# A change to a kernel

A Trainium2 kernel in raw Bass. Each change is traced through the code before it is run; then its result is given, and at the end why.

## The inputs

From the reference program:

~~~python
kernel_name = 'mk_flamingo_gated_d1_seqx_r4_c88f54'
~~~

The reference program's inputs, by name, type and shape:

~~~text
x: float32 [32, 112, 256]
ctx_1024: float32 [32, 375, 256]
g_xattn: float32 [1]
g_ffn: float32 [1]
L0_xattn_Wq: float32 [256, 256]
L0_xattn_bq: float32 [256]
L0_xattn_Wk: float32 [256, 256]
L0_xattn_bk: float32 [256]
L0_xattn_Wv: float32 [256, 256]
L0_xattn_bv: float32 [256]
L0_xattn_Wo: float32 [256, 256]
L0_xattn_bo: float32 [256]
L0_xattn_w1: float32 [64, 3]
L0_xattn_b1: float32 [64]
L0_xattn_w2: float32 [64, 64]
L0_xattn_b2: float32 [64]
L0_xattn_w3: float32 [1, 64]
L0_xattn_b3: float32 [1]
L0_ffn_w_gate: float32 [1024, 256]
L0_ffn_w_up: float32 [1024, 256]
L0_ffn_w_down: float32 [256, 1024]
~~~

## The kernel

This version passes the check below. Parts that the changes do not touch are left out, as marked.

~~~python
import math
from contextlib import ExitStack
import concourse.bass as bass
from concourse import mybir
F32 = mybir.dt.float32
BF16 = mybir.dt.bfloat16
ALU = mybir.AluOpType
ACT = mybir.ActivationFunctionType
AX = mybir.AxisListType
B, SQ, SK, D = 32, 112, 375, 256
H, DK = 16, 16
P = 128
C = D // P
HG = P // DK
KC = 3
KR = P
KEYS = [min(KR, SK - c * KR) for c in range(KC)]
SKP = KC * KR
VW = 32
F = 1024
FC = F // P
DH = 64
LOG_T_MIN, LOG_T_MAX = math.log(0.1), math.log(10.0)
EPS = 1e-5
ROUND = 1.5 * 2.0 ** 23
FLT_MAX = 3.4028234663852886e38
PARTS = 3
K_STACK = [0, 1, 2, 0, 1, 0]
STACK = len(K_STACK) * DK
MROW = STACK
SLOTS = 8
RING = 4
KRING = 6
CRING = 6
VRING = 3
SRING = 8
K_AHEAD = 3
Q_AHEAD = 2
V_LAG = 2
BACK = 26
O_LAG = 4
P_LAG = 5
FIRST_LN = 4
LN2 = math.log(2.0)
TILES = B * SQ // P
GROUP = 2
EARLY_TILES = 22
EARLY_GROUPS = EARLY_TILES // GROUP
XSC_MIN = 1e-5 * math.sqrt(EPS)
GROUPS = TILES // GROUP
TAIL = SLOTS * B + 2
def gated_block(nc, x_d, ctx_d, cst, out_d):
    qbounce = nc.dram_tensor("qbounce", (KRING, PARTS, DK * H, SQ), BF16).ap()
    x2_d = nc.dram_tensor("x2_dram", (B, SQ, D), F32).ap()
    x2_rows = x2_d.rearrange("b s d -> (b s) d")
    out_rows = out_d.rearrange("b s d -> (b s) d")
    es = ExitStack()
    with es:
        def sb(name, shape, dt=F32):
            return es.enter_context(nc.sbuf_tensor(name, shape, dt))
        def ps(name, shape, dt=F32):
            return es.enter_context(nc.psum_tensor(name, shape, dt))
        def sem(name):
            return es.enter_context(nc.semaphore(name))
# ... lines 65 to 71 left out
        ident, identb = sb("ident_sb", [P, P]), sb("identb_sb", [P, P], BF16)
# ... lines 73 to 105 left out
        def x_home(first, end, home, at):
            return home[:, at * D:(at + end - first) * D].rearrange("s (b d) -> s b d", d=D)
        def x_row(b):
            for home, first, end, at in homes:
                if first <= b < end:
                    return home[:, (at + b - first) * D:(at + b - first + 1) * D]
        FW = D * F // P
# ... lines 113 to 123 left out
        hmax, hsc, hinv, ysc = sb("hmax", [P, TILES]), sb("hsc", [P, TILES]), sb("hinv", [P, TILES]), sb("ysc", [P, TILES])
# ... lines 125 to 128 left out
        in_kf = kf.ap().bitcast(BF16).rearrange("p c k -> p (c k)")
        room_at = [0]
        def roomy(ring, elements, bf16=False):
            first = room_at[0]
            each = elements // 2 if bf16 else elements
            room_at[0] = first + ring * each
            view = room.ap().bitcast(BF16) if bf16 else room.ap()
            scale = 2 if bf16 else 1
            return [view[:, scale * (first + i * each):scale * (first + (i + 1) * each)] for i in range(ring)]
        sg, hh, hr = roomy(2, F), roomy(2, F), roomy(2, F)
        hq, hqt = roomy(2, F, True), roomy(2, F, True)
        yo, xr = roomy(2, D), roomy(4, D)
        def need(k):
            return (P * k + P - 1) // SQ
        def xqt(k):
            slot = k % EARLY_TILES
            home, at = (in_kp, slot) if slot < 17 else (in_kf, slot - 17)
            return home[:, at * D:(at + 1) * D].rearrange("p (c r) -> p c r", c=C)
        p_s = [ps(f"p_s{i}", [P, 2, 512]) for i in range(2)]
        p_t = [ps(f"p_t{i}", [P, 512]) for i in range(2)]
        p_o = ps("p_o", [P, 512])
        p_m = ps("p_m", [P, 512])
        RIDE, RIDE_H, RIDE_G = SK, H // 4 * SQ, H // 4 * SQ + 2 * H
# ... lines 152 to 157 left out
        OT_AT, XT_AT = 2, 7
        last_ride = p_t[1][:, 0:C * SQ].rearrange("p (c q) -> p c q", c=C)
        p_g, p_u = p_s[0], p_s[1]
        p_ht = p_t[0].ap().bitcast(BF16)
        p_y = [p_o, p_m]
        def st_home(r, i):
            return p_s[1][:, i, :] if r + BACK >= TAIL and r % 2 == 1 else p_t[i][:, :]
        def ride_of(t, m5):
            return last_ride if m5 == B - 1 else ride[t % 2]
        def p_xq(i):
            home = p_s[0].ap().bitcast(BF16).rearrange("p b k -> p (b k)") if i < EARLY_GROUPS else p_t[1].ap().bitcast(BF16)
            return home[:, 0:GROUP * D].rearrange("p (g c r) -> p g c r", g=GROUP, c=C)
# ... lines 170 to 192 left out
        s_gfl, s_abs, s_tot, s_tn, s_scl, s_wqx, s_fw = (sem(f"s_f_{i}") for i in (
            "gate_loaded", "abs_sums", "total", "totals_chain", "scaled", "levels_chain", "levels"))
        s_xl2 = [sem(f"s_f_stat_tile{i}") for i in range(2)]
        s_bn2, s_ln2, s_sq2 = sem("s_f_bn"), sem("s_f_ln"), sem("s_f_sqrt")
        s_gl = [sem(f"s_f_x_group{i}") for i in range(2)]
        s_ag, s_gx, s_gr, s_gq, s_gt, s_gc, s_gs = (sem(f"s_f_x_{i}") for i in ("means", "chain", "rounded", "quant", "transposed", "copied", "scales"))
        s_g, s_u, s_sg, s_h, s_hmx, s_hsc, s_hinv, s_hr, s_hcl, s_hq = (sem(f"s_f_{i}") for i in (
            "gated", "up", "silu", "h", "hmax", "hscale", "hinverse", "hround", "hclip", "hquant"))
        s_ht, s_htc, s_y, s_ysc, s_yo = (sem(f"s_f_{i}") for i in ("ht", "ht_copied", "down", "yscale", "y"))
        s_xr = [sem(f"s_f_residual{i}") for i in range(4)]
        s_out = [sem(f"s_f_out{i}") for i in range(2)]
        WEIGHTS = 12
        PRP_ROWS, PRP_LN2, PRP_ONES, PRP_VA = 2, 3, 4, 4 + VRING
        WQ, TGBO, W1B = 3, 4, 7
        ABS_AT, TOT_AT, VA_AT = 5, 9, 15
        SCALE_AT, LEVELS_AT, SCALED = (17, 10, 11), (20, 11, 13), (3, 1, 2)
        TN_TOT, TN_SCALE, TN_TGD = 2, 3, 4
        LN_FIRST, LN_AGGR, LN_VPE, LN_ALL = 4, 6, 7, 8
        def count(per_batch, n, extra=0):
            return per_batch * n + extra
        def ring_count(per_use, n, ring):
            return per_use * (n // ring + 1)
        ORDER = ["Q", "V0", "V1", "OP", "K0", "K1", "OB", "V2"]
        OF = {"Q": Q_AHEAD, "V0": -V_LAG, "V1": -V_LAG, "V2": -V_LAG, "OP": -P_LAG, "K0": K_AHEAD, "K1": K_AHEAD, "OB": -O_LAG}
        def active(piece, n):
            return 0 <= n + OF[piece] < B
        def emptied(piece, n):
            b = n + OF[piece]
            return {
                "Q": (s_qc, count(1, b, 1)),
                "V0": (s_vc, count(3, b, 1)), "V1": (s_vc, count(3, b, 2)), "V2": (s_vc, count(3, b, 3)),
                "K0": (s_kc, count(2, b, 1)), "K1": (s_kc, count(2, b, 2)),
                "OB": (s_on, count(1, b, 1)), "OP": (s_x2, count(1, b, 1)),
            }[piece]
        def before(piece, n):
            at = ORDER.index(piece)
            while n >= -K_AHEAD:
                at -= 1
                if at < 0:
                    n, at = n - 1, SLOTS - 1
                if n >= -K_AHEAD and active(ORDER[at], n):
                    return emptied(ORDER[at], n)
            return None
        def pair_of(n):
            return n % 2 == 0 and 2 <= n <= B
        BETWEEN = {SLOTS * (B + 3) + 3: 0, SLOTS * (B + 3) + 6: 1, SLOTS * (B + 4) + 1: 2, SLOTS * (B + 4) + 3: 3, SLOTS * (B + 4) + 7: 4, SLOTS * (B + 5) + 6: 5}
        X_AT, SQ_AT = TAIL, 7
        VAR_AT, RSTD_AT, RSTD_LATE = TAIL + 16, SLOTS * (B + 3) + 3, 18
        LATE_AT = {8: EARLY_GROUPS, 11: EARLY_GROUPS + 1, 14: EARLY_GROUPS + 2}
        def group_at(t, lag):
            i, odd = divmod(t - X_AT - lag, 2)
            return i if odd == 0 and 0 <= i < EARLY_GROUPS else None
        def timeline(slot, tile):
            for t in range(-SLOTS * K_AHEAD, SLOTS * (B + P_LAG + 1) + 7):
                slot(t)
                if t in BETWEEN:
                    tile(BETWEEN[t])
            for s in range(len(BETWEEN), TILES + 5):
                tile(s)
        block = es.enter_context(nc.Block())
        @block.sync
        def _(sp):
            def load_ctx(b):
                sp.dma_start(ctxt[:, b % CRING], ctx_d[b].rearrange("(c p) k -> p c k", p=P)).then_inc(s_ctx[b % CRING], 16)
            def load_xa(b):
                sp.dma_start(xa[:, b % 2, :], x_d[b]).then_inc(s_xa[b % 2], 16)
            def load_w(dst, name, done):
                sp.dma_start(dst[:, :, :], cst[name].rearrange("(c p) o -> p c o", p=P)).then_inc(done, 16)
# ... lines 261 to 284 left out
            def load_group(i):
                if i >= 2:
                    sp.wait_ge(s_gx, count(4, i - 2, 1))
                for g in range(GROUP):
                    k = GROUP * i + g
                    sp.dma_start(xl[:, i % 2, g, :], x2_rows[P * k:P * (k + 1)]).then_inc(s_gl[i % 2], 16)
            def slot(t):
                n, p = divmod(t, SLOTS)
                f = n + 2
                if p == 0 and 0 <= n and n + 3 < B:
                    if n + 3 >= CRING:
                        sp.wait_ge(s_vmm, count(3, n + 3 - CRING, 3))
                    load_ctx(n + 3)
                if p in (2, 3) and 0 <= f < B:
                    c = p - 2
                    if c == 0 and f >= KRING:
                        sp.wait_ge(s_st, count(2 * SLOTS, f - KRING, 2 * SLOTS))
                    sp.wait_ge(s_kp2, count(2, f, c + 1))
                    for i, part in enumerate(K_STACK):
                        dst = kst[f % KRING][i * DK:(i + 1) * DK].rearrange("d (h c) k -> d h c k", c=C)[:, :, c, 0:SK]
                        sp.dma_start(dst, kp[:, f % 2, c, part, :]).then_inc(s_kst[f % KRING], 16)
                if p == 3 and 0 <= n - 1 < B:
                    b = n - 1
                    sp.wait_ge(s_mtc, count(1, b, 1))
                    sp.dma_start(qst[b % KRING][MROW:MROW + PARTS], nmt[:, :]).then_inc(s_mrow, 16)
                if p == 4 and 0 <= f < B:
                    sp.wait_ge(s_qp2, count(1, f, 1))
                    sp.dma_start(qbounce[f % KRING].rearrange("r (p c) q -> p r (c q)", c=C),
                                 qp[:, f % 2].rearrange("p r c q -> p r (c q)")).then_inc(s_qd, 16)
                if p == 5 and 2 <= n + 4 < B:
                    sp.wait_ge(s_xn, count(1, n + 4 - 2, 1))
                    load_xa(n + 4)
                if p == 5 and 0 <= n - 4 < B:
                    m = n - 4
                    if m >= 2:
                        sp.wait_ge(s_x2, count(1, m - 2, 1))
                    sp.dma_start(xm[:, m % 2, :], x_d[m]).then_inc(s_xm[m % 2], 16)
                if p == 5 and 0 <= n - P_LAG < B:
                    m5 = n - P_LAG
                    sp.wait_ge(s_x2, count(1, m5, 1))
                    sp.dma_start(x2_d[m5], x2[:, m5 % 2, :]).then_inc(s_x2d[m5 % 2], 16)
                if p == 7 and 0 <= f < B:
                    sp.wait_ge(s_qd, count(16, f, 16))
                    for row, first in ((0, 0), (3, 1), (5, 2)):
                        src = qbounce[f % KRING][first:PARTS].rearrange("r (d h) q -> (r d) (h q)", d=DK)
                        dst = qst[f % KRING][row * DK:(row + PARTS - first) * DK].rearrange("p h q -> p (h q)")
                        sp.dma_start(dst, src).then_inc(s_qst[f % KRING], 16)
                if t == 0:
                    sp.wait_ge(s_ln, LN_FIRST + 1)
                    for i, name in enumerate(("wgt", "wut", "wdt")):
                        sp.dma_start(wraw[i], cst[name].rearrange("(c p) o -> p c o", p=P)).then_inc(s_wl[i], 16)
                b = n - P_LAG - 1
                if p == 6 and 0 <= b < B:
                    sp.wait_ge(s_x2d[b % 2], ring_count(16, b, 2))
                    for k in range(TILES):
                        if need(k) == b:
                            if k >= 2:
                                sp.wait_ge(s_bn2, count(1, k - 2, 1))
                            sp.dma_start(xt[:, k % 2, :], x2_rows[P * k:P * (k + 1)]).then_inc(s_xl2[k % 2], 16)
                i = group_at(t, -3)
                if i is not None:
                    if i == 0:
                        sp.wait_ge(s_vmm, count(3, 27, 3))
                    load_group(i)
            def tile(s):
                n = s - 4
                if 0 <= n < TILES:
                    sp.wait_ge(s_yo, count(1, n, 1))
                    sp.dma_start(out_rows[P * n:P * (n + 1)], yo[n % 2]).then_inc(s_out[n % 2], 16)
                n = s
                if 0 <= n < TILES:
                    if n == 0:
                        sp.wait_ge(s_st, 2 * SLOTS * B)
                    if n >= 4:
                        sp.wait_ge(s_yo, count(1, n - 4, 1))
                    sp.dma_start(xr[n % 4], x2_rows[P * n:P * (n + 1)]).then_inc(s_xr[n % 4], 16)
                if s + 1 in LATE_AT:
                    load_group(LATE_AT[s + 1])
            timeline(slot, tile)
            for i in range(2):
                sp.wait_ge(s_out[i], 16 * (TILES // 2))
        @block.gpsimd
        def _(pool):
            nc.gpsimd.memset(stacks[0:MROW + PARTS, :, :, SK:SKP].rearrange("p i h k -> p (i h) k"), 0.0).then_inc(s_prp, 1)
            pool.wait_ge(s_prp, 1)
# ... lines 370 to 375 left out
            def split_k(b, c):
                pool.wait_ge(s_kc, count(2, b, c + 1))
                if b >= 2:
                    pool.wait_ge(s_kst[(b - 2) % KRING], ring_count(192, b - 2, KRING))
                hi, mid, lo = (kp[:, b % 2, c, i] for i in range(PARTS))
                done = count(6, b, 3 * c)
                nc.gpsimd.tensor_scalar(hi, kf[:, c], 1.0, 0.0, ALU.mult, ALU.add).then_inc(s_kx, 1)
                pool.wait_ge(s_kx, done + 1)
                nc.gpsimd.tensor_tensor(kf[:, c], kf[:, c], hi, ALU.subtract).then_inc(s_kx, 1)
                pool.wait_ge(s_kx, done + 2)
                nc.gpsimd.tensor_scalar(mid, kf[:, c], 1.0, 0.0, ALU.mult, ALU.add).then_inc(s_kx, 1)
                pool.wait_ge(s_kx, done + 3)
                nc.gpsimd.tensor_tensor(lo, kf[:, c], mid, ALU.subtract).then_inc(s_kp2, 1)
            def split_q(b):
# ... lines 390 to 393 left out
                done = count(3, b)
                nc.gpsimd.tensor_scalar(hi, qf[:, :, :], 1.0, 0.0, ALU.mult, ALU.add).then_inc(s_qx, 1)
                pool.wait_ge(s_qx, done + 1)
                pool.wait_ge(s_qs, count(1, b, 1))
                nc.gpsimd.tensor_tensor(qf[:, :, :], qf[:, :, :], hi, ALU.subtract).then_inc(s_qx, 1)
                pool.wait_ge(s_qx, done + 2)
                nc.gpsimd.tensor_scalar(mid, qf[:, :, :], 1.0, 0.0, ALU.mult, ALU.add).then_inc(s_qx, 1)
                pool.wait_ge(s_qx, done + 3)
                nc.gpsimd.tensor_tensor(lo, qf[:, :, :], mid, ALU.subtract).then_inc(s_qp2, 1)
            odd, even = float(SK // 2), float(SK - SK // 2)
            def slot(t):
                n, p = divmod(t, SLOTS)
                m, m5 = n - O_LAG, n - P_LAG
                if p == 0 and 0 <= n - 1 < B:
# ... lines 408 to 410 left out
                    if b > 0:
                        pool.wait_ge(s_mt, count(1, b))
                    nc.gpsimd.tensor_scalar(nmp[:, 0], src, 1.0, 0.0, ALU.mult, ALU.add).then_inc(s_mpx, 1)
                    pool.wait_ge(s_mpx, count(3, b, 1))
                    nc.gpsimd.tensor_tensor(nmr[:, :], src, nmp[:, 0], ALU.subtract).then_inc(s_mpx, 1)
                    pool.wait_ge(s_mpx, count(3, b, 2))
                    nc.gpsimd.tensor_scalar(nmp[:, 1], nmr[:, :], 1.0, 0.0, ALU.mult, ALU.add).then_inc(s_mpx, 1)
                    pool.wait_ge(s_mpx, count(3, b, 3))
                    nc.gpsimd.tensor_tensor(nmp[:, 2], nmr[:, :], nmp[:, 1], ALU.subtract).then_inc(s_mp, 1)
                if p == 1 and pair_of(n - 1):
                    j = (n - 1) // 2
                    pool.wait_ge(s_lt, j)
                    if j > 1:
                        pool.wait_ge(s_c, j - 1)
                    nc.gpsimd.tensor_scalar(ltc[:, :], lt[:, :], LOG_T_MIN, LOG_T_MAX, ALU.max, ALU.min).then_inc(s_ltx, 1)
                if p == 0 and 0 <= n + 2 < B:
                    split_k(n + 2, 1)
# ... lines 428 to 436 left out
                if p == 3 and pair_of(n):
# ... lines 438 to 440 left out
                    def upto(i):
                        pool.wait_ge(s_fx, 9 * (j - 1) + i)
# ... lines 443 to 445 left out
                    else:
                        pool.wait_ge(s_h1, j - 1)
                    nc.gpsimd.tensor_scalar(fe[:, :], me, even / odd, 0.0, ALU.mult, ALU.add).then_inc(s_fx, 1)
                    nc.gpsimd.tensor_tensor(fb[:, :], me, mo, ALU.subtract).then_inc(s_fx, 1)
                    upto(1)
                    nc.gpsimd.tensor_tensor(fa[:, :], fe[:, :], mo, ALU.add).then_inc(s_fx, 1)
                    upto(3)
                    nc.gpsimd.tensor_scalar(fe[:, :], fb[:, :], even * odd / SK, 0.0, ALU.mult, ALU.add).then_inc(s_fx, 1)
                    nc.gpsimd.tensor_tensor(fc[:, :], ve, vo, ALU.add).then_inc(s_fx, 1)
                    nc.gpsimd.tensor_tensor(prod[:, :, :], sumq[:, t0:t0 + 2, :], sumk[:, t0:t0 + 2, :], ALU.mult).then_inc(s_fx, 1)
                    upto(4)
# ... lines 457 to 460 left out
                    upto(7)
                    nc.gpsimd.tensor_tensor(fc[:, :], fc[:, :], fe[:, :], ALU.add).then_inc(s_fx, 1)
                if p == 4 and pair_of(n):
                    j = n // 2
# ... lines 465 to 469 left out
                if p == 4 and 0 <= n + 3 < B:
                    x = n + 3
                    pool.wait_ge(s_ln, LN_FIRST if x < FIRST_LN else LN_ALL)
                    if x > 0:
                        pool.wait_ge(s_xt, count(1, x))
                    pool.wait_ge(s_xa[x % 2], ring_count(16, x, 2))
                    nc.gpsimd.tensor_scalar(xn[:, :], xa[:, x % 2, :], mv[:, x, 0:1], rstd[:, x:x + 1], ALU.subtract, ALU.mult).then_inc(s_xn, 1)
                if p == 6 and 0 <= n + 3 < B:
                    split_k(n + 3, 0)
                if p == 7 and 0 <= m < B:
                    pool.wait_ge(s_on, count(1, m, 1))
                    nc.gpsimd.tensor_scalar(onn[:, :], on[:, :], 0.0, -FLT_MAX, ALU.min, ALU.max).then_inc(s_onx, 1)
                    nc.gpsimd.tensor_scalar(on[:, :], on[:, :], FLT_MAX, 0.0, ALU.min, ALU.max).then_inc(s_onx, 1)
                    if m > 0:
                        pool.wait_ge(s_ott, count(1, m))
                    pool.wait_ge(s_onx, count(2, m, 2))
                    nc.gpsimd.tensor_tensor(ong[:, :], onn[:, :], on[:, :], ALU.add).then_inc(s_ong, 1)
                for i in range(3):
                    if t == LEVELS_AT[i]:
                        pool.wait_ge(s_scl, SCALED[i])
                        nc.gpsimd.tensor_scalar(wraw[i], wraw[i], ROUND + 1.0, ROUND - 1.0, ALU.min, ALU.max).then_inc(s_wqx, 1)
                    if t == LEVELS_AT[i] + 1:
                        pool.wait_ge(s_wqx, SCALED[i])
                        nc.gpsimd.tensor_scalar(wq8[i][:, :], wraw[i], 1.0, -ROUND, ALU.mult, ALU.add).then_inc(s_fw, 1)
                if t == VA_AT:
                    pool.wait_ge(s_fw, 2)
                    for i in range(VRING):
                        nc.gpsimd.memset(va[i][:, :, :, DK:VW], 1.0).then_inc(s_prp, 1)
                        pool.wait_ge(s_prp, PRP_ONES + 1 + i)
            def tile(s):
                n = s - 1
                if 0 <= n < TILES:
                    pool.wait_ge(s_hsc, count(1, n, 1))
                    if n == 0:
                        pool.wait_ge(s_tn, TN_TGD)
                    nc.gpsimd.tensor_tensor(ysc[:, n:n + 1], tgd[:, :], hsc[:, n:n + 1], ALU.mult).then_inc(s_ysc, 1)
                    pool.wait_ge(s_hr, count(1, n, 1))
                    if n >= 2:
                        pool.wait_ge(s_ht, count(1, n - 2, 1))
                    nc.gpsimd.tensor_scalar(hr[n % 2], hr[n % 2], ROUND + 127.0, ROUND - 128.0, ALU.min, ALU.max).then_inc(s_hcl, 1)
                    pool.wait_ge(s_hcl, count(1, n, 1))
                    nc.gpsimd.tensor_scalar(hq[n % 2], hr[n % 2], 1.0, -ROUND, ALU.mult, ALU.add).then_inc(s_hq, 1)
            timeline(slot, tile)
        @block.vector
        def _(dve):
            steps = [0]
            def chain(ins, done, at):
                steps[0] += 1
                ins.then_inc(done, 1)
                dve.wait_ge(done, at)
            dve.wait_ge(s_x0, 16)
# ... lines 521 to 534 left out
            def setup(i):
                if i == 0:
                    dve.wait_ge(s_x, 16 * (len(homes) - 1))
                for b in range(FIRST_LN + 2 * i, FIRST_LN + 2 * i + 2):
                    if b < B:
# ... lines 540 to 556 left out
            def slot(t):
# ... lines 558 to 560 left out
                    setup(t + SLOTS * K_AHEAD)
                def copy_v(b, ch):
                    if ch == 0 and b == 0:
                        dve.wait_ge(s_prp, PRP_VA)
                    if ch == 0 and b >= VRING:
                        dve.wait_ge(s_pv, count(4, b - VRING, 4))
                    dve.wait_ge(s_vmm, count(3, b, ch + 1))
                    nc.vector.tensor_tensor(va[b % VRING][0:KEYS[ch], ch, :, 0:DK], p_m[0:KEYS[ch], 0:D].rearrange("k (h d) -> k h d", d=DK),
                                            bv[0:KEYS[ch], :].rearrange("k (h d) -> k h d", d=DK), ALU.add).then_inc(s_vc, 1)
                i = group_at(t, 4)
                if i is not None:
                    copy_group(i)
                i = group_at(t, 2)
                if i is not None:
                    quant_group(i)
                i = group_at(t, 0)
                if i is not None:
                    x_group(i)
                if p == 0 and 0 <= v - 1 < B:
                    copy_v(v - 1, 2)
                if p == 1 and 0 <= n + Q_AHEAD < B:
                    b = n + Q_AHEAD
                    dve.wait_ge(s_qmm, count(1, b, 1))
                    if b > 0:
                        dve.wait_ge(s_qp2, count(1, b))
                    nc.vector.tensor_tensor(qf[:, :, :], p_m[:, 0:C * SQ].rearrange("p (c q) -> p c q", c=C),
                                            bq[:, :].unsqueeze(2).to_broadcast([P, C, SQ]), ALU.add).then_inc(s_qc, 1)
                    dve.wait_ge(s_qc, count(1, b, 1))
                    nc.vector.tensor_reduce(sumq[:, b % SRING, :], qf[:, :, :], axis=AX.X, op=ALU.add).then_inc(s_qs, 1)
                if p == 2 and 0 <= v < B:
                    copy_v(v, 0)
                if p == 3 and 0 <= v < B:
                    copy_v(v, 1)
                if p == 4 and 0 <= m5 < B:
                    dve.wait_ge(s_op, count(1, m5, 1))
                    dve.wait_ge(s_xb, count(1, m5, 1))
                    if m5 >= 2:
                        dve.wait_ge(s_x2d[m5 % 2], ring_count(16, m5 - 2, 2))
                    nc.vector.scalar_tensor_tensor(out=x2[:, m5 % 2, :], in0=p_m[0:SQ, 0:D], scalar=tg[0:SQ, 0:1], in1=xm[:, m5 % 2, :],
                                                   op0=ALU.mult, op1=ALU.add).then_inc(s_x2, 1)
                if p == 7 and 0 <= m < B:
                    ob = p_m[0:SQ, 0:H * VW].rearrange("q (h v) -> q h v", v=VW)
# ... lines 603 to 632 left out
                if 0 <= t < SLOTS * B:
                    nc.vector.tensor_reduce(nm[:, n % RING, 2 * p:2 * p + 2], p_s[t % 2][0:SQ, :, 0:SK], axis=AX.X, op=ALU.max,
                                            negate=True).then_inc(s_max, 1)
                b = n - P_LAG - 2
                if p == 5 and 0 <= b < B:
                    for k in range(TILES):
                        if need(k) == b:
                            dve.wait_ge(s_xl2[k % 2], ring_count(16, k, 2))
                            nc.vector.bn_stats(st2[:, k, :], xt[:, k % 2, :]).then_inc(s_bn2, 1)
                if p == 6 and 0 <= b < B:
# ... lines 643 to 646 left out
                if t == TOT_AT:
                    dve.wait_ge(s_tot, 1)
                    nc.vector.tensor_scalar(wtot[:, :], p_t[0][:, 0:3], 1.0 / (D * F), None, ALU.mult).then_inc(s_tn, 1)
                    dve.wait_ge(s_tn, 1)
                    nc.vector.tensor_scalar(wtot[:, :], wtot[:, :], 1e-5, None, ALU.max).then_inc(s_tn, 1)
                    dve.wait_ge(s_tn, TN_TOT)
                    nc.vector.reciprocal(wscale[:, :], wtot[:, :]).then_inc(s_tn, 1)
                    dve.wait_ge(s_pra, 2)
                    nc.vector.tensor_tensor(tgd[:, :], tgf[:, :], wtot[:, 2:3], ALU.mult).then_inc(s_tn, 1)
                if t == VAR_AT:
                    rows_var(0, EARLY_TILES, 0)
                if t == RSTD_AT:
                    rows_scale(0, EARLY_TILES, 0)
            def rows_var(first, end, j):
                dve.wait_ge(s_ag, end)
                nc.vector.tensor_scalar(vpe2[:, first:end], mv2[:, first:end, 1], EPS, None, ALU.add).then_inc(s_ln2, 1)
            def rows_scale(first, end, j):
                dve.wait_ge(s_sq2, j + 1)
                nc.vector.reciprocal(rstd2[:, first:end], sdev2[:, first:end]).then_inc(s_ln2, 1)
                dve.wait_ge(s_ln2, count(3, j, 2))
                dve.wait_ge(s_gx, count(4, end // GROUP))
                nc.vector.tensor_tensor(rstd2[:, first:end], rstd2[:, first:end], xsc[:, first:end], ALU.mult).then_inc(s_ln2, 1)
                dve.wait_ge(s_ln2, count(3, j, 3))
                nc.vector.tensor_scalar(gsc[:, first:end], rstd2[:, first:end], wtot[:, 0:1], None, ALU.mult).then_inc(s_gs, 1)
                nc.vector.tensor_scalar(usc[:, first:end], rstd2[:, first:end], wtot[:, 1:2], None, ALU.mult).then_inc(s_gs, 1)
            def x_group(i):
                of = slice(GROUP * i, GROUP * (i + 1))
                dve.wait_ge(s_gl[i % 2], ring_count(16 * GROUP, i, 2))
                dve.wait_ge(s_ag, GROUP * (i + 1))
                if i == 0:
                    dve.wait_ge(s_bn, SLOTS * B)
                if i >= 2:
                    dve.wait_ge(s_gq, count(1, i - 2, 1))
                for g in range(GROUP):
                    k = GROUP * i + g
                    last = nc.vector.tensor_scalar(fxn[:, i % 2, g], xl[:, i % 2, g], mv2[:, k, 0:1], None, ALU.subtract)
                last.then_inc(s_gx, 1)
                dve.wait_ge(s_gx, count(4, i, 1))
                nc.vector.tensor_reduce(xmax[:, of], fxn[:, i % 2], axis=AX.X, op=ALU.max, apply_absolute_value=True).then_inc(s_gx, 1)
                dve.wait_ge(s_gx, count(4, i, 2))
                nc.vector.tensor_scalar(xsc[:, of], xmax[:, of], XSC_MIN, 1.0 / 127.0, ALU.max, ALU.mult).then_inc(s_gx, 1)
                dve.wait_ge(s_gx, count(4, i, 3))
                nc.vector.reciprocal(xinv[:, of], xsc[:, of]).then_inc(s_gx, 1)
            def quant_group(i):
                dve.wait_ge(s_gr, count(1, i, 1))
                if i == 0:
                    dve.wait_ge(s_qd, 16 * B)
                if i >= 2:
                    dve.wait_ge(s_gt, count(1, i - 2, 1))
                nc.vector.tensor_scalar(fxq[:, i % 2], fxn[:, i % 2], -ROUND, 127.0, ALU.add, ALU.min).then_inc(s_gq, 1)
            def copy_group(i):
                dve.wait_ge(s_gt, count(1, i, 1))
                if i == 0:
                    dve.wait_ge(s_kp2, count(2, B - 1, 2))
                    for b in (B - 2, B - 1):
                        dve.wait_ge(s_kst[b % KRING], ring_count(192, b, KRING))
                for g in range(GROUP):
                    k = GROUP * i + g
                    if k >= EARLY_TILES:
                        dve.wait_ge(s_u, count(1, k - EARLY_TILES, 1))
                    last = nc.vector.tensor_copy(xqt(k), p_xq(i)[:, g])
                last.then_inc(s_gc, 1)
            def tile(s):
                if s == SQ_AT:
                    rows_var(EARLY_TILES, TILES, 1)
                if s == RSTD_LATE:
                    rows_scale(EARLY_TILES, TILES, 1)
                if s - 2 in LATE_AT:
                    copy_group(LATE_AT[s - 2])
                if s - 1 in LATE_AT:
                    quant_group(LATE_AT[s - 1])
                n = s - 4
                if 0 <= n < TILES:
                    dve.wait_ge(s_y, count(1, n, 1))
                    dve.wait_ge(s_ysc, count(1, n, 1))
                    dve.wait_ge(s_xr[n % 4], ring_count(16, n, 4))
                    if n >= 2:
                        dve.wait_ge(s_out[n % 2], ring_count(16, n - 2, 2))
                    nc.vector.scalar_tensor_tensor(out=yo[n % 2], in0=p_y[n % 2][:, 0:D], scalar=ysc[:, n:n + 1],
                                                   in1=xr[n % 4], op0=ALU.mult, op1=ALU.add).then_inc(s_yo, 1)
                n = s
                if 0 <= n < TILES:
                    dve.wait_ge(s_sg, count(1, n, 1))
                    dve.wait_ge(s_u, count(1, n, 1))
                    dve.wait_ge(s_gs, 4 if n >= EARLY_TILES else 2)
                    if n >= 2:
                        dve.wait_ge(s_hr, count(1, n - 2, 1))
                    nc.vector.scalar_tensor_tensor(out=hh[n % 2].rearrange("p (b k) -> p b k", b=2), in0=p_u[:, :, :], scalar=usc[:, n:n + 1],
                                                   in1=sg[n % 2].rearrange("p (b k) -> p b k", b=2), op0=ALU.mult, op1=ALU.mult).then_inc(s_h, 1)
                    dve.wait_ge(s_h, count(1, n, 1))
                    nc.vector.tensor_reduce(hmax[:, n:n + 1], hh[n % 2], axis=AX.X, op=ALU.max, apply_absolute_value=True).then_inc(s_hmx, 1)
                    dve.wait_ge(s_hmx, count(1, n, 1))
                    nc.vector.tensor_scalar(hsc[:, n:n + 1], hmax[:, n:n + 1], 1e-5, 1.0 / 127.0, ALU.max, ALU.mult).then_inc(s_hsc, 1)
                    dve.wait_ge(s_hsc, count(1, n, 1))
                    nc.vector.reciprocal(hinv[:, n:n + 1], hsc[:, n:n + 1]).then_inc(s_hinv, 1)
                if s in LATE_AT:
                    x_group(LATE_AT[s])
            timeline(slot, tile)
        @block.scalar
        def _(act):
            act.wait_ge(s_ln, 3)
            nc.scalar.activation(sdev[0:SQ, 0:FIRST_LN], vpe[0:SQ, 0:FIRST_LN], ACT.Sqrt).then_inc(s_lnq, 1)
            def slot(t):
# ... lines 750 to 763 left out
                    if f > 0:
                        act.wait_ge(s_kp2, count(2, f - 1, c + 1))
                    nc.scalar.activation(kf[:, c], p_m[:, 0:SK], ACT.Identity, bias=bk[:, c:c + 1],
                                         accum_out=sumk[:, f % SRING, c:c + 1]).then_inc(s_kc, 1)
                if p == 7 and pair_of(n):
                    act.wait_ge(s_h2, n // 2)
                    if n > 2:
                        act.wait_ge(s_h3, n // 2 - 1)
                    nc.scalar.activation(hid2[:, :], t_h2, ACT.Gelu, bias=b2[:, 0:1]).then_inc(s_g2, 1)
                if t == RSTD_AT:
                    act.wait_ge(s_ln2, 1)
                    nc.scalar.activation(sdev2[:, 0:EARLY_TILES], vpe2[:, 0:EARLY_TILES], ACT.Sqrt).then_inc(s_sq2, 1)
                for i in range(3):
                    if t == ABS_AT + i:
                        act.wait_ge(s_wl[i], 16)
                        nc.scalar.activation(wq8[i][:, :], wraw[i], ACT.Abs, accum_out=wsum[:, i:i + 1]).then_inc(s_abs, 1)
                    if t == SCALE_AT[i]:
                        act.wait_ge(s_tn, TN_SCALE)
                        nc.scalar.activation(wraw[i], wraw[i], ACT.Copy, scale=wscale[:, i:i + 1], bias=ROUND).then_inc(s_scl, 1)
                if p == 0 and pair_of(n - 1):
                    act.wait_ge(s_h3, (n - 1) // 2)
                    if n > 3:
                        act.wait_ge(s_ltx, (n - 1) // 2 - 1)
                    nc.scalar.activation(lt[:, :], t_h3, ACT.Identity, bias=b3[:, 0:1]).then_inc(s_lt, 1)
                if p == 2 and pair_of(n - 1):
                    if n == 3:
                        act.wait_ge(s_prp, PRP_LN2)
                    act.wait_ge(s_ltx, (n - 1) // 2)
                    r0 = (n - 3) % RING
                    nc.scalar.activation(ct[:, r0:r0 + 2].rearrange("p b h -> p (b h)"), ltc[:, :], ACT.Exp, scale=-1.0, bias=ln2[:, 0:1]).then_inc(s_c, 1)
                if p == 2 and 0 <= n - 1 < B:
                    b = n - 1
# ... lines 796 to 805 left out
                if 0 <= r < SLOTS * B:
# ... lines 807 to 809 left out
                    for i in range(2):
# ... lines 811 to 816 left out
                        nc.scalar.activation(pt[:, (2 * r + i) % 8], st_home(r, i)[:, 0:KC * SQ].rearrange("k (c q) -> k c q", c=KC), ACT.Exp,
                                             scale=ct[:, nr % RING, h:h + 1]).then_inc(s_e2, 1)
                if 0 <= t - 1 < SLOTS * B:
                    ne, pe_ = divmod(t - 1, SLOTS)
# ... lines 821 to 828 left out
                if p == 6 and pair_of(n):
                    act.wait_ge(s_h1, n // 2)
                    if n > 2:
                        act.wait_ge(s_h2, n // 2 - 1)
                    nc.scalar.activation(hid1[:, :], t_h1, ACT.Gelu, bias=b1[:, 0:1]).then_inc(s_g1, 1)
                i = group_at(t, 1)
                if i is not None:
                    round_group(i)
            def round_group(i):
                act.wait_ge(s_gx, count(4, i, 4))
                for g in range(GROUP):
                    k = GROUP * i + g
                    last = nc.scalar.activation(fxn[:, i % 2, g], fxn[:, i % 2, g], ACT.Copy, scale=xinv[:, k:k + 1], bias=ROUND)
                last.then_inc(s_gr, 1)
            def tile(s):
                n = s
                if 0 <= n < TILES:
                    act.wait_ge(s_g, count(1, n, 1))
                    act.wait_ge(s_gs, 4 if n >= EARLY_TILES else 2)
                    if n >= 2:
                        act.wait_ge(s_h, count(1, n - 2, 1))
                    nc.scalar.activation(sg[n % 2].rearrange("p (b k) -> p b k", b=2), p_g[:, :, :], ACT.Silu, scale=gsc[:, n:n + 1]).then_inc(s_sg, 1)
                n = s - 1
                if 0 <= n < TILES:
                    act.wait_ge(s_hinv, count(1, n, 1))
                    if n >= 2:
                        act.wait_ge(s_hq, count(1, n - 2, 1))
                    nc.scalar.activation(hr[n % 2], hh[n % 2], ACT.Copy, scale=hinv[:, n:n + 1], bias=ROUND).then_inc(s_hr, 1)
                n = s - 2
                if 0 <= n < TILES:
                    act.wait_ge(s_ht, count(1, n, 1))
                    if n >= 2:
                        act.wait_ge(s_y, count(1, n - 2, 1))
                    nc.scalar.copy(hqt[n % 2], p_ht).then_inc(s_htc, 1)
                if s in LATE_AT:
                    round_group(LATE_AT[s])
                if s == SQ_AT:
                    act.wait_ge(s_ln2, 4)
                    nc.scalar.activation(sdev2[:, EARLY_TILES:TILES], vpe2[:, EARLY_TILES:TILES], ACT.Sqrt).then_inc(s_sq2, 1)
            timeline(slot, tile)
        @block.tensor
        def _(pe):
            def take(piece, n):
                free = before(piece, n)
                if free is not None:
                    pe.wait_ge(*free)
            def slot(t):
# ... lines 876 to 878 left out
                if t >= 2:
                    pe.wait_ge(s_e1, min(t - 1, SLOTS * B))
                if p == OT_AT and 0 <= m5 < B:
                    pe.wait_ge(s_ong, count(1, m5, 1))
                    if m5 == B - 1:
                        pe.wait_ge(s_e2, 2 * SLOTS * B)
                    elif t >= TAIL:
                        pe.wait_ge(s_gc, max(0, min(EARLY_GROUPS, (t - X_AT - 2) // 2)))
                    for c in range(C):
                        last = nc.tensor.transpose(ride_of(t, m5)[:, c, :], ong[:, c * P:(c + 1) * P], ident[0:SQ, 0:SQ])
# ... lines 889 to 899 left out
                if 0 <= t < SLOTS * B:
                    if t == 1:
                        pe.wait_ge(s_xtc, K_AHEAD)
                    if p == 0:
                        pe.wait_ge(s_kst[n % KRING], ring_count(192, n, KRING))
                        pe.wait_ge(s_qst[n % KRING], ring_count(48, n, KRING))
                    for i in range(2):
                        h = 2 * p + i
# ... lines 908 to 977 left out
                if p in (4, 5) and active("K0", n):
                    c = p - 4
                    take(f"K{c}", n)
                    if c == 0:
                        if f == 0:
                            pe.wait_ge(s_wk, 32)
                        pe.wait_ge(s_ctx[f % CRING], ring_count(16, f, CRING))
                    for k in range(C):
                        last = mm(p_m[:, 0:SK], wk[:, k, c * P:(c + 1) * P], ctxt[:, f % CRING, k, :], start=(k == 0), stop=(k == C - 1))
# ... lines 987 to 1015 left out
                if p == 7 and pair_of(n):
                    pe.wait_ge(s_g2, n // 2)
                    mm(t_h3, w3b[:, :], hid2[:, :], start=True, stop=True).then_inc(s_h3, 1)
                if t == TOT_AT:
                    pe.wait_ge(s_abs, 3)
                    pe.wait_ge(s_prp, PRP_ONES)
                    mm(p_t[0][:, 0:3], ones, wsum[:, :], start=True, stop=True).then_inc(s_tot, 1)
                i = group_at(t, 3)
                if i is not None:
                    if i == 0:
                        pe.wait_ge(s_e1, SLOTS * B)
                    pe.wait_ge(s_otc, min(B - 1, (t - OT_AT) // SLOTS - P_LAG + 1))
                    transpose_group(i)
            def transpose_group(i):
                pe.wait_ge(s_gq, count(1, i, 1))
                if i > 0:
                    pe.wait_ge(s_gc, count(1, i))
                for g in range(GROUP):
                    for c in range(C):
                        last = nc.tensor.transpose(p_xq(i)[:, g, c, :], fxq[:, i % 2, g, c * P:(c + 1) * P], identb[:, :])
                last.then_inc(s_gt, 1)
            def product(dst, wm, n):
                for hf in range(2):
                    for k in range(C):
                        last = nc.tensor.matmul(dst[:, hf, :], xqt(n)[:, k, :], wq8[wm][:, k * F + hf * 512:k * F + (hf + 1) * 512],
                                                start=(k == 0), stop=(k == C - 1))
                return last
            def tile(s):
                n = s
                if 0 <= n < TILES:
                    pe.wait_ge(s_gc, count(1, n // GROUP, 1))
                    if n == 0:
                        pe.wait_ge(s_gc, EARLY_GROUPS)
                        pe.wait_ge(s_otc, B - 1)
                        pe.wait_ge(s_fw, 3)
                    else:
                        pe.wait_ge(s_sg, count(1, n))
                    product(p_g, 0, n).then_inc(s_g, 1)
                n = s - 2
                if 0 <= n < TILES:
                    pe.wait_ge(s_hq, count(1, n, 1))
                    if n > 0:
                        pe.wait_ge(s_htc, count(1, n))
                    for c in range(FC):
                        last = nc.tensor.transpose(p_ht[:, c * P:(c + 1) * P], hq[n % 2][:, c * P:(c + 1) * P], identb[:, :])
                    last.then_inc(s_ht, 1)
                n = s
                if 0 <= n < TILES:
                    if n == 0:
                        pe.wait_ge(s_e2, 2 * SLOTS * B)
                    else:
                        pe.wait_ge(s_h, count(1, n))
                    product(p_u, 1, n).then_inc(s_u, 1)
                n = s - 3
                if 0 <= n < TILES:
                    pe.wait_ge(s_htc, count(1, n, 1))
                    if n == 0:
                        pe.wait_ge(s_oc, B)
                    elif n == 1:
                        pe.wait_ge(s_x2, B)
                    else:
                        pe.wait_ge(s_yo, count(1, n - 2, 1))
                    for k in range(FC):
                        last = nc.tensor.matmul(p_y[n % 2][:, 0:D], hqt[n % 2][:, k * P:(k + 1) * P], wq8[2][:, k * D:(k + 1) * D], start=(k == 0), stop=(k == FC - 1))
                    last.then_inc(s_y, 1)
                if s - 1 in LATE_AT:
                    if LATE_AT[s - 1] == EARLY_GROUPS:
                        pe.wait_ge(s_otc, B)
                    transpose_group(LATE_AT[s - 1])
            timeline(slot, tile)
def kernel(x, ctx_1024, g_xattn, g_ffn, L0_xattn_Wq, L0_xattn_bq, L0_xattn_Wk, L0_xattn_bk, L0_xattn_Wv, L0_xattn_bv,
# ... lines 1087 to 1091 left out
    def rows(a, n=P):
        a = np.asarray(a).reshape(-1)
        return np.broadcast_to(a, (n, a.size))
    def by_tile(w):
        w = np.asarray(w)
        return w.reshape(HG, C, DK, -1).transpose(1, 2, 0, 3).reshape(D, -1)
    arrays = {
# ... lines 1099 to 1108 left out
        "ident": np.eye(P, dtype=np.float32), "hmask": np.tile(np.eye(HG, dtype=np.float32), (DK, 1)),
# ... lines 1110 to 1112 left out
    aps = {k[:-5]: nc.dram_tensor(k, a.shape, mybir.dt.from_np(a.dtype), kind="ExternalInput").ap() for k, a in arrays.items()}
    out = nc.dram_tensor("out_dram", (B, SQ, D), F32, kind="ExternalOutput").ap()
# ... lines 1115 to 1117 left out
~~~

## The check

Each version is built for the chip and then run in the instruction-level simulator with its race detector on. The run must end, and the outputs must be finite and agree with the reference within bounds. A version can fail by a data race, a semaphore race, a deadlock, NaN or inf, wrong values, a read of memory that it has not written, or a refusal by the build. The simulator fills memory that was never written with NaN and refuses most reads of bytes that still belong to an earlier tile.

## Change 1, to the kernel above

~~~diff
--- before.py
+++ after.py
@@ -46,6 +46,7 @@
 GROUP = 2
 EARLY_TILES = 22
 EARLY_GROUPS = EARLY_TILES // GROUP
+HRING, XRING = 3, 6
 XSC_MIN = 1e-5 * math.sqrt(EPS)
 GROUPS = TILES // GROUP
 TAIL = SLOTS * B + 2
@@ -135,9 +136,9 @@
             view = room.ap().bitcast(BF16) if bf16 else room.ap()
             scale = 2 if bf16 else 1
             return [view[:, scale * (first + i * each):scale * (first + (i + 1) * each)] for i in range(ring)]
-        sg, hh, hr = roomy(2, F), roomy(2, F), roomy(2, F)
-        hq, hqt = roomy(2, F, True), roomy(2, F, True)
-        yo, xr = roomy(2, D), roomy(4, D)
+        sg, hh, hr = roomy(2, F), roomy(2, F), roomy(HRING, F)
+        hq, hqt = roomy(HRING, F, True), roomy(2, F, True)
+        yo, xr = roomy(2, D), roomy(XRING, D)
         def need(k):
             return (P * k + P - 1) // SQ
         def xqt(k):
@@ -199,7 +200,7 @@
         s_g, s_u, s_sg, s_h, s_hmx, s_hsc, s_hinv, s_hr, s_hcl, s_hq = (sem(f"s_f_{i}") for i in (
             "gated", "up", "silu", "h", "hmax", "hscale", "hinverse", "hround", "hclip", "hquant"))
         s_ht, s_htc, s_y, s_ysc, s_yo = (sem(f"s_f_{i}") for i in ("ht", "ht_copied", "down", "yscale", "y"))
-        s_xr = [sem(f"s_f_residual{i}") for i in range(4)]
+        s_xr = [sem(f"s_f_residual{i}") for i in range(XRING)]
         s_out = [sem(f"s_f_out{i}") for i in range(2)]
         WEIGHTS = 12
         PRP_ROWS, PRP_LN2, PRP_ONES, PRP_VA = 2, 3, 4, 4 + VRING
@@ -235,9 +236,9 @@
             return None
         def pair_of(n):
             return n % 2 == 0 and 2 <= n <= B
-        BETWEEN = {SLOTS * (B + 3) + 3: 0, SLOTS * (B + 3) + 6: 1, SLOTS * (B + 4) + 1: 2, SLOTS * (B + 4) + 3: 3, SLOTS * (B + 4) + 7: 4, SLOTS * (B + 5) + 6: 5}
+        BETWEEN = {SLOTS * (B + 3) + 4: 0, SLOTS * (B + 3) + 7: 1, SLOTS * (B + 4) + 2: 2, SLOTS * (B + 4) + 3: 3, SLOTS * (B + 4) + 7: 4, SLOTS * (B + 5) + 6: 5}
         X_AT, SQ_AT = TAIL, 7
-        VAR_AT, RSTD_AT, RSTD_LATE = TAIL + 16, SLOTS * (B + 3) + 3, 18
+        VAR_AT, SQRT_AT, RSTD_AT, RSTD_LATE = SLOTS * B + 6, SLOTS * B + 7, SLOTS * (B + 3) + 2, 18
         LATE_AT = {8: EARLY_GROUPS, 11: EARLY_GROUPS + 1, 14: EARLY_GROUPS + 2}
         def group_at(t, lag):
             i, odd = divmod(t - X_AT - lag, 2)
@@ -247,7 +248,7 @@
                 slot(t)
                 if t in BETWEEN:
                     tile(BETWEEN[t])
-            for s in range(len(BETWEEN), TILES + 5):
+            for s in range(len(BETWEEN), TILES + 6):
                 tile(s)
         block = es.enter_context(nc.Block())
         @block.sync
@@ -347,7 +348,7 @@
                         sp.wait_ge(s_vmm, count(3, 27, 3))
                     load_group(i)
             def tile(s):
-                n = s - 4
+                n = s - 5
                 if 0 <= n < TILES:
                     sp.wait_ge(s_yo, count(1, n, 1))
                     sp.dma_start(out_rows[P * n:P * (n + 1)], yo[n % 2]).then_inc(s_out[n % 2], 16)
@@ -355,9 +356,9 @@
                 if 0 <= n < TILES:
                     if n == 0:
                         sp.wait_ge(s_st, 2 * SLOTS * B)
-                    if n >= 4:
-                        sp.wait_ge(s_yo, count(1, n - 4, 1))
-                    sp.dma_start(xr[n % 4], x2_rows[P * n:P * (n + 1)]).then_inc(s_xr[n % 4], 16)
+                    if n >= XRING:
+                        sp.wait_ge(s_yo, count(1, n - XRING, 1))
+                    sp.dma_start(xr[n % XRING], x2_rows[P * n:P * (n + 1)]).then_inc(s_xr[n % XRING], 16)
                 if s + 1 in LATE_AT:
                     load_group(LATE_AT[s + 1])
             timeline(slot, tile)
@@ -504,11 +505,11 @@
                         pool.wait_ge(s_tn, TN_TGD)
                     nc.gpsimd.tensor_tensor(ysc[:, n:n + 1], tgd[:, :], hsc[:, n:n + 1], ALU.mult).then_inc(s_ysc, 1)
                     pool.wait_ge(s_hr, count(1, n, 1))
-                    if n >= 2:
-                        pool.wait_ge(s_ht, count(1, n - 2, 1))
-                    nc.gpsimd.tensor_scalar(hr[n % 2], hr[n % 2], ROUND + 127.0, ROUND - 128.0, ALU.min, ALU.max).then_inc(s_hcl, 1)
+                    if n >= HRING:
+                        pool.wait_ge(s_ht, count(1, n - HRING, 1))
+                    nc.gpsimd.tensor_scalar(hr[n % HRING], hr[n % HRING], ROUND + 127.0, ROUND - 128.0, ALU.min, ALU.max).then_inc(s_hcl, 1)
                     pool.wait_ge(s_hcl, count(1, n, 1))
-                    nc.gpsimd.tensor_scalar(hq[n % 2], hr[n % 2], 1.0, -ROUND, ALU.mult, ALU.add).then_inc(s_hq, 1)
+                    nc.gpsimd.tensor_scalar(hq[n % HRING], hr[n % HRING], 1.0, -ROUND, ALU.mult, ALU.add).then_inc(s_hq, 1)
             timeline(slot, tile)
         @block.vector
         def _(dve):
@@ -570,12 +571,6 @@
                 i = group_at(t, 4)
                 if i is not None:
                     copy_group(i)
-                i = group_at(t, 2)
-                if i is not None:
-                    quant_group(i)
-                i = group_at(t, 0)
-                if i is not None:
-                    x_group(i)
                 if p == 0 and 0 <= v - 1 < B:
                     copy_v(v - 1, 2)
                 if p == 1 and 0 <= n + Q_AHEAD < B:
@@ -653,6 +648,12 @@
                     nc.vector.reciprocal(wscale[:, :], wtot[:, :]).then_inc(s_tn, 1)
                     dve.wait_ge(s_pra, 2)
                     nc.vector.tensor_tensor(tgd[:, :], tgf[:, :], wtot[:, 2:3], ALU.mult).then_inc(s_tn, 1)
+                i = group_at(t, 2)
+                if i is not None:
+                    quant_group(i)
+                i = group_at(t, 0)
+                if i is not None:
+                    x_group(i)
                 if t == VAR_AT:
                     rows_var(0, EARLY_TILES, 0)
                 if t == RSTD_AT:
@@ -715,15 +716,15 @@
                     copy_group(LATE_AT[s - 2])
                 if s - 1 in LATE_AT:
                     quant_group(LATE_AT[s - 1])
-                n = s - 4
+                n = s - 5
                 if 0 <= n < TILES:
                     dve.wait_ge(s_y, count(1, n, 1))
                     dve.wait_ge(s_ysc, count(1, n, 1))
-                    dve.wait_ge(s_xr[n % 4], ring_count(16, n, 4))
+                    dve.wait_ge(s_xr[n % XRING], ring_count(16, n, XRING))
                     if n >= 2:
                         dve.wait_ge(s_out[n % 2], ring_count(16, n - 2, 2))
                     nc.vector.scalar_tensor_tensor(out=yo[n % 2], in0=p_y[n % 2][:, 0:D], scalar=ysc[:, n:n + 1],
-                                                   in1=xr[n % 4], op0=ALU.mult, op1=ALU.add).then_inc(s_yo, 1)
+                                                   in1=xr[n % XRING], op0=ALU.mult, op1=ALU.add).then_inc(s_yo, 1)
                 n = s
                 if 0 <= n < TILES:
                     dve.wait_ge(s_sg, count(1, n, 1))
@@ -770,7 +771,7 @@
                     if n > 2:
                         act.wait_ge(s_h3, n // 2 - 1)
                     nc.scalar.activation(hid2[:, :], t_h2, ACT.Gelu, bias=b2[:, 0:1]).then_inc(s_g2, 1)
-                if t == RSTD_AT:
+                if t == SQRT_AT:
                     act.wait_ge(s_ln2, 1)
                     nc.scalar.activation(sdev2[:, 0:EARLY_TILES], vpe2[:, 0:EARLY_TILES], ACT.Sqrt).then_inc(s_sq2, 1)
                 for i in range(3):
@@ -851,10 +852,10 @@
                 n = s - 1
                 if 0 <= n < TILES:
                     act.wait_ge(s_hinv, count(1, n, 1))
-                    if n >= 2:
-                        act.wait_ge(s_hq, count(1, n - 2, 1))
-                    nc.scalar.activation(hr[n % 2], hh[n % 2], ACT.Copy, scale=hinv[:, n:n + 1], bias=ROUND).then_inc(s_hr, 1)
-                n = s - 2
+                    if n >= HRING:
+                        act.wait_ge(s_hq, count(1, n - HRING, 1))
+                    nc.scalar.activation(hr[n % HRING], hh[n % 2], ACT.Copy, scale=hinv[:, n:n + 1], bias=ROUND).then_inc(s_hr, 1)
+                n = s - 3
                 if 0 <= n < TILES:
                     act.wait_ge(s_ht, count(1, n, 1))
                     if n >= 2:
@@ -1051,13 +1052,13 @@
                     else:
                         pe.wait_ge(s_sg, count(1, n))
                     product(p_g, 0, n).then_inc(s_g, 1)
-                n = s - 2
+                n = s - 3
                 if 0 <= n < TILES:
                     pe.wait_ge(s_hq, count(1, n, 1))
                     if n > 0:
                         pe.wait_ge(s_htc, count(1, n))
                     for c in range(FC):
-                        last = nc.tensor.transpose(p_ht[:, c * P:(c + 1) * P], hq[n % 2][:, c * P:(c + 1) * P], identb[:, :])
+                        last = nc.tensor.transpose(p_ht[:, c * P:(c + 1) * P], hq[n % HRING][:, c * P:(c + 1) * P], identb[:, :])
                     last.then_inc(s_ht, 1)
                 n = s
                 if 0 <= n < TILES:
@@ -1066,7 +1067,7 @@
                     else:
                         pe.wait_ge(s_h, count(1, n))
                     product(p_u, 1, n).then_inc(s_u, 1)
-                n = s - 3
+                n = s - 4
                 if 0 <= n < TILES:
                     pe.wait_ge(s_htc, count(1, n, 1))
                     if n == 0:
~~~

### Trace

1. Hunks in diff order.
- Constants: `HRING, XRING = 3, 6`.
- `roomy`: `hr` and `hq` go to 3 slots and `xr` to 6, which moves every later offset.
- `s_xr`: 6 semaphores.
- `BETWEEN`: tile 0 after slot 284 (was 283), tile 1 after 287 (286), tile 2 after 290 (289). Tiles 3, 4, 5 stay at 291, 295, 302.
- `VAR_AT` becomes 262 (was 274), the new `SQRT_AT` is 263 (was 283), and `RSTD_AT` is 282 (was 283).
- Tile loop runs to s = 33.
- SP: output at s-5, `xr` ring 6.
- Pool: `hr`/`hq` ring 3.
- DVE: `quant_group` and `x_group` move later in the slot; `yo` at s-5.
- ACT: Sqrt at `SQRT_AT`, `hr` ring 3, `hqt` copy at s-3.
- PE: `hq` transposes at s-3, down product at s-4.

2. Space. Words of `room`: `sg` 0..2047, `hh` 2048..4095, `hr` 4096..7167, `hq` 7168..8703, `hqt` 8704..9727, `yo` 9728..10239, `xr` 10240..11775. That is 47,104 bytes against 38,912 before. The declaration of `room` is left out. The first `xr` load waits `s_st` for `2 * SLOTS * B`, the count that frees the key stacks. Six stacks of 16 x 384 bf16 are 73,728 bytes, while six query stacks of 16 x 112 are only 21,504, too little even for the old layout. The larger size holds the new end; this placement is inferred, not printed.

3. Are 22 aggregates ready at slot 262? `need(21)` = 2815 // 112 = 25 and `need(22)` = 26. `bn_stats` of tile 21 is at n = 32, p = 5, slot 261. The aggregate branch at p = 6 with b = 25 is slot 262, and `if t == VAR_AT` stands below it. Its body (643 to 646) is left out, but `x_group` needs `s_ag` at one per tile. So `dve.wait_ge(s_ag, end)` with end = 22 is met by instructions above it on the same queue. One slot earlier it would hang; at 262 it does not.

4. Load for tile 21: SP issues it at p = 6, n = 31, slot 254, after `s_x2d` for batch 25, whose store is at slot 245. Nothing there depends on slot 262.

5. `s_ln2` values: `rows_var` makes 1; ACT at 263 waits 1 and raises `s_sq2` to 1. At 282 DVE waits `s_sq2` 1, its reciprocal makes 2, the product makes 3, with waits on 2 and 3. The late `rows_var` makes 4, and ACT waits 4. No other increment can satisfy the early wait. `rows_scale` needs `s_gx` at 44: `x_group(10)` is at slot 278, so it is met. `s_gs` reaches 2 before tile 0, after slot 284.

6. Does the DVE move create a cycle? `x_group(i)` is at 258+2i, ACT rounds at 259+2i, quant is at 260+2i, PE transposes at 261+2i, the copy is at 262+2i. Every consumer is at least one slot later. At slot 260 DVE now passes its p = 4 work first: `s_op` comes from PE's OP work around slot 259, and PE first waits for `s_gq` at 261. PE slot 282 waits `s_gc` 11; the copy of group 10 is still at the top of DVE slot 282 and needs PE slot 281. No cycle forms. The ring waits (`s_gq`, `s_gt`, `s_gl`) travelled with the functions, and `load_group(i)` at 255+2i waits for `x_group(i-2)` at 254+2i.

7. `hr`, first trips: n = 0, 1, 2 fill slots 0, 1, 2 without a ring wait. n = 3 reuses slot 0 after `s_hq` >= 1, which the Pool raises on finishing its read of `hr[0]`. At n = 27, `s_hq` >= 25 means n = 24 is done, the same slot. Clamp and quantise name `hr[n % HRING]`, and so does ACT. `hq[0]` is rewritten at n = 3 after `s_ht` >= 1, raised by PE's last transpose of n = 0; the Trainium skill states in its TensorE page that matmuls complete in program order, so one increment covers all eight. PE reads `hq[n % HRING]`. All three engines agree.

8. `hh` remains a ring of two: DVE at n waits `s_hr` >= n-1, so ACT has read n-2. `hqt` is also two: ACT at n waits `s_y` >= n-1, so the down product of n-2 has finished. The lag change does not weaken either wait.

9. Cycle check of tile s:
- PE: gate(s) needs `s_sg` of s-1; transposes(s-3) need Pool tile s-2 and the ACT copy of s-4 (tile s-1); up(s) needs `s_h` of s-1; down(s-4) needs the ACT copy at tile s-1.
- ACT: copy(s-3) needs PE's transposes earlier in tile s, plus `s_y` of s-5 from PE tile s-1; `hr`(s-1) needs Pool tile s-3.
- Pool: n = s-1 needs ACT tile s, and `s_ht` of s-4 from PE tile s-1.
- DVE: `yo`(s-5) needs PE tile s-1.

None of these PE waits is on tile s of ACT, Pool or DVE, so the waits listed here close no cycle.

10. `xr`: n = 6 overwrites slot 0 after `s_yo` >= 1, raised by the only reader. DVE waits `ring_count(16, n, XRING)`: n = 5 wants 16 on semaphore 5, n = 6 wants 32 on semaphore 0, n = 27 wants 16 x 5 = 80 on semaphore 3 (n = 3, 9, 15, 21, 27: five loads). Each semaphore has one load in flight, since the previous was consumed, so the Trainium skill's DMA warning about two transfers filling one count does not apply. Source rows: tile 5 needs batch 6, long stored; the loop tiles from 6 come after the slot 302 wait on batch 31.

11. `yo`: DVE at n waits for output n-2, which SP issues at tile n+3 against DVE's n+5. The last output is n = 27 at s = 32, inside the range to 33, and SP's final wait is 14 x 16 per semaphore.

12. PSUM. Could the later tiles meet slot work? Gate product 0 writes `p_s[0]` after `s_gc` 11 and `s_otc` 31. The up product waits `s_e2` 512, which frees `p_s[1]` and both `p_t`. Slot 290 writes `last_ride` in `p_t[1]`, while `p_ht` is `p_t[0]`, a different tensor and bank. Down 0 in `p_o` waits `s_oc` 32; down 1 in `p_m` waits `s_x2` 32, now at tile 5 after slot 302, and DVE's x2 of batch 31 is at slot 292. Tile 2 behind slot 290 waits for `s_ong` 32 from Pool slot 287, issued before Pool's tile 1. `p_y` reuse waits `s_yo` >= n-1, made at DVE tile n+3, with PE at n+4.

13. Late groups: load at tile 7, `x_group` and round at 8, quant and transpose at 9, copy at 10, with the `s_u` wait unchanged. The `s_otc` 32 guard on `p_t[1]` remains.

14. Could the early Sqrt hit shared bytes? The homes of `vpe2` and `sdev2` are left out. Columns 0..21 are disjoint from the late write of 22..27. The affected calculations keep their formulas and operands.

15. Weighing: the riskiest new access is the third `hr`/`hq` slot, closed by the `s_hq` and `s_ht` waits at n - `HRING`; the tightest timing is `rows_var` at 262, closed by its place below the aggregate branch. The unseen extent of `room` is the main doubt. The forecast is a pass.

Verdict before the run: it passes the check (chance of passing: 87 in 100).

### Result

The version passed the check. It also gave the right result on a Trainium2 chip.

## Why change 1 passed

A near version deadlocked:

~~~text
DeadlockException: Deadlock detected!
simulate(): machine quiescent with 19 timeline(s) still parked — deadlock:
  Core 0: DVE waits for PE, PE waits for DVE.
  Core 0: DVE is stuck at I-5875 (EventSemaphore, just before kernel.py:618): s_ot (Sem180) is 28 and must be >= 29. PE I-15636 (Matmult, kernel.py:889) would add 1, but comes 1 instruction after I-15635, where PE is stuck; 3 more instructions would add to it.
  Core 0: PE is stuck at I-15635 (Matmult, kernel.py:889): s_f_x_copied (Sem207) is 2 and must be >= 3. DVE I-5879 (TensorCopy, kernel.py:708) would add 1, but comes 3 instructions after I-5875, where DVE is stuck; 11 more instructions would add to it.
[cut]
~~~

From that version to this one:

~~~diff
--- before.py
+++ after.py
@@ -569,4 +569,7 @@
                     nc.vector.tensor_tensor(va[b % VRING][0:KEYS[ch], ch, :, 0:DK], p_m[0:KEYS[ch], 0:D].rearrange("k (h d) -> k h d", d=DK),
                                             bv[0:KEYS[ch], :].rearrange("k (h d) -> k h d", d=DK), ALU.add).then_inc(s_vc, 1)
+                i = group_at(t, 4)
+                if i is not None:
+                    copy_group(i)
                 if p == 0 and 0 <= v - 1 < B:
                     copy_v(v - 1, 2)
@@ -646,7 +649,4 @@
                     dve.wait_ge(s_pra, 2)
                     nc.vector.tensor_tensor(tgd[:, :], tgf[:, :], wtot[:, 2:3], ALU.mult).then_inc(s_tn, 1)
-                i = group_at(t, 4)
-                if i is not None:
-                    copy_group(i)
                 i = group_at(t, 2)
                 if i is not None:
~~~

The tightest place is the DVE copy against PE's attention-output transpose, which share a slot. At p = `OT_AT`, PE runs `pe.wait_ge(s_gc, max(0, min(EARLY_GROUPS, (t - X_AT - 2) // 2)))`. With `X_AT` = 258, slot 266 (m5 = 28) asks for (266 - 260) // 2 = 3. `group_at(t, 4)` puts the copy of group 2 at 262 + 4 = 266, the same slot. DVE also waits in that slot for `s_ot`, which PE raises only after its `s_gc` wait.

This version keeps `copy_group(i)` at the top of the DVE slot, ahead of the `s_ot` wait. The copy needs only the transposes of group 2, from PE slot 265, so it can run; PE passes, and `s_ot` follows.

The near version placed `copy_group` beside the moved `quant_group` and `x_group`, late in the slot. Its message shows the cycle: DVE I-5875 wants `s_ot` 29 with 28 present, PE I-15635 wants `s_f_x_copied` 3 with 2 present, and the TensorCopy I-5879 that supplies it stands 3 instructions behind I-5875. The slot is likely 266, by the counts.

The rule comes from the code and the message: an increment cannot stand behind a wait on its own queue whose producer needs that increment. The quant and x steps may move, since their printed consumers are in later slots.

The trace in hindsight. Step 6 decided it, by noting that "the copy of group 10 is still at the top of DVE slot 282" while PE slot 282 waits for 11. It never set that against the `s_ot` wait in the same DVE slot. One sentence there is false: "Every consumer is at least one slot later". PE slots 266, 274 and 282 need 3, 7 and 11 copies, and groups 2, 6 and 10 are copied in those same slots. Step 15 ranked the `hr`/`hq` slot and `rows_var` above this place. Step 2 inferred where `room` lies, step 3 rested on a left-out aggregate body, and step 14 on left-out homes. The pass settles those doubts for this version; other numbers recount correctly.

To carry over. When steps of a software pipeline move within a slot of one engine, list every wait on each step's semaphore, find consumers in the same slot, and check that the step stays ahead of any wait on its own queue that such a consumer must satisfy.
